# A change to a kernel

A Trainium2 kernel in raw Bass. Each change is traced through the code before it is run; then its result is given, and at the end why.

## The inputs

From the reference program:

~~~python
kernel_name = 'mk_gnn_preln_d2_gnn_r8_f19c20'
~~~

The reference program's inputs, by name, type and shape:

~~~text
x: float32 [6250, 128]
src: int32 [206250]
dst: int32 [206250]
edge_attr_64: float32 [206250, 64]
L0_gnn_W1: float32 [128, 128]
L0_gnn_b1: float32 [128]
L0_gnn_W2: float32 [128, 128]
L0_gnn_b2: float32 [128]
L1_gnn_u: float32 [64, 64]
L1_gnn_w1: float32 [256, 256]
L1_gnn_b1: float32 [256]
L1_gnn_w2: float32 [256, 256]
L1_gnn_b2: float32 [256]
L1_gnn_w3: float32 [256, 128]
L1_gnn_b3: float32 [128]
~~~

## The kernel

This version passes the check below. Parts that the changes do not touch are left out, as marked.

~~~python
from contextlib import ExitStack
import concourse.bass as bass
from concourse import mybir
ALU = mybir.AluOpType
ACT = mybir.ActivationFunctionType
AX = mybir.AxisListType
F32 = mybir.dt.float32
F16 = mybir.dt.float16
I32 = mybir.dt.int32
I16 = mybir.dt.int16
P = 128
N, F = 6250, 128
E = 206250
HI = -(-N // P)
NP = HI * P
TAIL = N - (HI - 1) * P
PN = 2
MV = PN * HI
WP = 4
WN = WP * PN
NW = NP // WN
GW = 8
UW = 4
UP = UW * WP
GU = GW // UW
GN = GW * WN
NG = NW // GW
BG = 7
NB = NG // BG
BN = BG * GN
HG = HI // BG
BP = BN // PN
TP = BP // 2
FETCHES = 2 * NB
AC = 10
AE = P * AC
AT = -(-E // AE)
OVER = AT * AE - E
AH = AT // 2
AW = 44
AQ = 3
AU = 6
# ... lines 43 to 49 stand in the diff
SPLIT = [(k, min(GB, HI - k)) for k in range(0, HI, GB)]
EF = 64
HOT = AQ * AC * AW + EF - AW
EC = E // P
ET = E - P * EC
EDGES = ((P, slice(0, EC)), (ET, slice(EC, EC + 1)))
PADC = 2
EP = E + P * PADC
SB = 7
SR = 150
NSR = E // SR
FAR = 1e6
CLIP = 1000
SC1 = 4096.0
TOP = 16384.0
EPS = 1e-5
ROUNDS = -(-E // P) + 1
AROUNDS = -(-NP // AW)
assert OVER % AC == 0 and 0 < OVER < AE and TURNS * AQ * AU == AT and TC == TURNS - 2 and AU % AS == 0
def build(nc, x, src, dst, attr, W1, b1, W2, b2, u, w1, c1, w2, c2, w3, c3, out):
    with ExitStack() as top:
        def sb(name, shape, dt, ctx=top):
            return ctx.enter_context(nc.sbuf_tensor(name, shape, dt))
        def ps(name, shape, ctx):
            return ctx.enter_context(nc.psum_tensor(name, shape, F32))
        def sem(name, ctx=top):
            return ctx.enter_context(nc.semaphore(name))
        def scratch(name, shape, dt):
            return nc.dram_tensor(name, shape, dt, kind="Internal").ap()
        ql_d = scratch("ql_d", (EP, 2), F32)
        first_d = scratch("first_d", (NP,), F32)
        dis_d = scratch("dis_d", (NP,), F32)
        hT_d = scratch("hT_d", (F, NP), F32)
        h1T_d = scratch("h1T_d", (F, NP), F32)
        adj_d = scratch("adj_d", (P, HI, NP), F16)
        ident = sb("ident", [P, P], F32)
        ones = sb("ones", [1, P], F32)
        dis = sb("dis", [P, HI], F32)
        pstart = sb("pstart", [TP, FETCHES], F32)
        pcode = sb("pcode", [TP, FETCHES], F32)
        rounds_i = sb("rounds_i", [1, 2], I32)
        iota_mv = sb("iota_mv", [P, MV], F16)
        iota_lo = sb("iota_lo", [P, P], F16)
        inv = sb("inv", [P, 1], F32)
        scale2 = sb("scale2", [P, 1], F32)
        inv2 = sb("inv2", [P, 1], F32)
        W1_sb = sb("W1_sb", [P, F], F32)
        agg = sb("agg", [EF, NP + AW], F32)
        b1_sb = sb("b1_sb", [P, 1], F32)
        class Chain:
            def __init__(self, eng, s):
                self.eng, self.s, self.n = eng, s, 0
            def step(self, ins):
                self.n += 1
                ins.then_inc(self.s, 1)
            def wait(self):
                self.eng.wait_ge(self.s, self.n)
            def link(self, ins):
                self.step(ins)
                self.wait()
            def reuse(self, k, depth):
                if k >= depth:
                    self.eng.wait_ge(self.s, self.n - depth + 1)
        start_1 = sb("start1", [TP, FETCHES], F32)
        start_i1 = sb("start_i1", [TP, 2, 2], I32)
# ... lines 115 to 145 left out
        TB = 4
        NT = 4
        CW = NT * P
        BATCH = [(k, min(TB, HI - k)) for k in range(0, HI, TB)]
        def load_nodes(sp, tile, s):
            sp.dma_start(tile[:, 0:HI - 1, :], x[0:(HI - 1) * P, :].rearrange("(c p) f -> p c f", p=P)).then_inc(s, 16)
            sp.dma_start(tile[0:TAIL, HI - 1, :], x[(HI - 1) * P:N, :]).then_inc(s, 16)
# ... lines 153 to 167 left out
        with ExitStack() as ph:
            rows = sb("rows", [P, RB * SB, SR], I32, ph)
# ... lines 170 to 186 left out
            pairT = sb("pairT", [HI, P // PN], F32, ph)
            startT = sb("startT", [FETCHES, TP * PN], F32, ph)
            mxT = sb("mxT", [HI, 1], F32, ph)
            mx = sb("mx", [1, 2], F32, ph)
            most_i = sb("most_i", [1, 1], I32, ph)
            rnd = sb("rnd", [1, 1], F32, ph)
            cap = sb("cap", [1, AROUNDS], F32, ph)
            from_i = sb("from_i", [1, AROUNDS], I32, ph)
            stats = sb("stats1", [P, HI, 6], F32, ph)
            mean_var = sb("mean_var1", [P, HI, 2], F32, ph)
            var, root, tmp, rstd, shift, deg, droot, dtmp, sdis = (sb(f"{n}_x", [P, HI], F32, ph) for n in (
                "var", "root", "tmp", "rstd", "shift", "deg", "droot", "dtmp", "sdis"))
            hT = sb("hT", [P, 2, TB * P], F32, ph)
            square = sb("square", [P, F], F32, ph)
            ones_p = sb("ones_p", [P, 1], F32, ph)
            norm = sb("norm", [P, 1], F32, ph)
            bound = sb("bound", [P, 1], F32, ph)
            arows = sb("arows", [P, AU, AQ, AC, EF], F32, ph)
            hot = sb("ahot", [P, AS, HOT], F32, ph)
            arel = hot[0:AH, :, :].rearrange("q s n -> q (s n)")[:, 0:2 * AE].rearrange("q (t e) -> q t e", t=2)
            relT = sb("relT", [P, AT, AC], F32, ph)
            iota_w = sb("iota_w", [P, AW], F32, ph)
            base_i = sb("base_i", [1, AT], I32, ph)
            at_i = sb("at_i", [1, TURNS], I32, ph)
            base_q = sb("base_q", [AH, 2], F32, ph)
            tp = ps("tp1", [P, 2, 512], ph)
            agg_p = ps("agg_p", [P, AS, 512], ph)
            heads_p = agg_p[:, :, :].rearrange("p b n -> p (b n)")
            small_p = ps("small_p", [P, 2, 512], ph)
            next_p = small_p[:, 0, 0:HI]
            mx_p = small_p[0:1, 0, 64:64 + HI]
            norm_p = ps("norm_p", [P, 1], ph)
            last_p = small_p[0:1, 0, 256:256 + AT]
            firstT_p, nextT_p, disT_p = (small_p[0:HI, 1, k * P:(k + 1) * P] for k in range(3))
            start_p = small_p[0:TP, 1, 3 * P:3 * P + FETCHES]
            s_h = sem("s_h1", ph)
            s_turned = sem("s_turned1", ph)
            s_kept = sem("s_kept1", ph)
            s_hT = [sem(f"s_hT{k}", ph) for k in range(2)]
            s_edges = sem("s_edges", ph)
            s_iota = sem("s_iota", ph)
            s_targets = sem("s_targets", ph)
            s_const = sem("s_const", ph)
            s_codes = sem("s_codes", ph)
            s_pads = sem("s_pads", ph)
            s_stored = sem("s_stored", ph)
            s_heads = sem("s_heads", ph)
            s_heads_f = sem("s_heads_f", ph)
            s_heads_p = sem("s_heads_p", ph)
            s_heads_b = sem("s_heads_b", ph)
            s_counted = sem("s_counted", ph)
            s_row_f = sem("s_row_f", ph)
            s_rows_i = sem("s_rows_i", ph)
            s_rows = [sem(f"s_rows{b}", ph) for b in range(HI // SB)]
            s_recounted = sem("s_recounted", ph)
            s_first = sem("s_first", ph)
            s_small_p = sem("s_small_p", ph)
            s_var = sem("s_var", ph)
            s_next = sem("s_next", ph)
            s_firstT = sem("s_firstT", ph)
            s_first_d = sem("s_first_d", ph)
            s_startT = sem("s_startT", ph)
            s_root = sem("s_root", ph)
            s_mxT = sem("s_mxT", ph)
            s_dis = sem("s_dis", ph)
# ... lines 252 to 258 stand in the diff
            s_base = sem("s_base", ph)
            s_arel = sem("s_arel", ph)
            s_aturned = sem("s_aturned", ph)
            s_akept = sem("s_akept", ph)
            s_rounds = sem("s_rounds", ph)
            s_loaded = [sem(f"s_loaded{k}", ph) for k in range(AU)]
            s_hot = sem("s_hot", ph)
            s_summed = sem("s_summed", ph)
            s_turn = sem("s_turn", ph)
            s_moved = sem("s_moved", ph)
            s_square = sem("s_square", ph)
            s_norm_p = sem("s_norm_p", ph)
            s_norm = sem("s_norm", ph)
            s_bound = sem("s_bound", ph)
            s_pstart = sem("s_pstart", ph)
            s_sdis = sem("s_sdis1", ph)
            s_scaled = sem("s_scaled", ph)
            s_hi = sem("s_hi1", ph)
            s_lo = sem("s_lo1", ph)
            AFILL = [(t, c, min(AK, AC - c)) for t in range(2) for c in range(0, AC, AK)]
            def attr_rounds(eng):
                eng.wait_ge(s_rounds, 1)
                return eng.value_load(rounds_i[0:1, 1:2], min_val=1, max_val=AROUNDS)
            def first_turn(eng, r):
                return eng.value_load(from_i[0:1, bass.ds(r, 1)], min_val=0, max_val=TURNS - 1)
            block = ph.enter_context(nc.Block())
            @block.sync
            def _(sp):
                with nc.allow_non_contiguous_dma(reason="one element of each row or tile, once"):
                    sp.dma_start(adst[0:AH - 1, 1, :], dst[AE - OVER:E - AE].rearrange("(q e) -> q e", e=2 * AE)[:, 0:AE]
                                 ).then_inc(s_adst, 16)
                    sp.dma_start(adst[1:AH, 0, :], dst[2 * AE - OVER:E].rearrange("(q e) -> q e", e=2 * AE)[:, 0:AE]
                                 ).then_inc(s_adst, 16)
                    sp.dma_start(adst[0:1, 0, :], dst[0:AE].rearrange("(q e) -> q e", q=1)).then_inc(s_adst, 16)
                    sp.dma_start(adst[AH - 1:AH, 1, :], dst[E - AE:E].rearrange("(q e) -> q e", q=1)).then_inc(s_adst, 16)
                    sp.dma_start(heads_i[:, :], dst.rearrange("(a r c) -> a r c", a=1, c=SR)[:, :, 0]
                                 ).then_inc(s_heads, 16)
                    sp.dma_start(base_i[:, 1:AT], dst[AE - OVER:E].rearrange("(a t e) -> a t e", a=1, e=AE)[:, :, 0]
                                 ).then_inc(s_base, 16)
                    sp.dma_start(base_i[:, 0:1], dst[0:1].rearrange("(a e) -> a e", a=1)).then_inc(s_base, 16)
                sp.wait_ge(s_const, 7)
                def load_unit(r, i, k):
                    n = (r * TURNS + i) * AU + k
                    if k == 0:
                        at = sp.value_load(at_i[0:1, bass.ds(i, 1)], min_val=0, max_val=E - AE)
                    gate(sp, s_summed, n + 1)
                    for q, m in ((0, 1), (1, AQ - 1)) if k == 0 else ((0, AQ),):
                        first = at if k == 0 and q == 0 else i * (AU * AQ * AE) + ((k * AQ + q) * AE - OVER)
                        sp.dma_start(arows[:, k, q:q + m, :, :].rearrange("p q c f -> p q (c f)"),
                                     attr[bass.ds(first, m * AE), :].rearrange("(q p c) f -> p q (c f)", q=m, p=P)
                                     ).then_inc(s_loaded[k], 16)
                with sp.Fori(0, TURNS - 1) as i:
                    for k in range(AU):
                        load_unit(0, i, k)
                rounds = attr_rounds(sp)
                with sp.Fori(0, rounds) as r:
                    start = first_turn(sp, r)
                    with sp.Fori(start, TURNS) as i:
                        for k in range(AU):
                            load_unit(r, i, k)
                sp.wait_ge(s_stored, 48)
                sp.wait_ge(s_first_d, 32)
                sp.wait_ge(s_w, 32)
            @block.gpsimd
            def _(pool):
# ... lines 324 to 329 left out
                nc.gpsimd.iota(at_i[:, :], [[AU * AQ * AE, TURNS]], base=-OVER, channel_multiplier=0,
# ... lines 331 to 339 left out
                nc.gpsimd.memset(from_i[:, 0:1], TURNS - 1).then_inc(s_const, 1)
# ... lines 341 to 350 left out
                for k in range(HI):
                    if k % SB == 0:
                        pool.wait_ge(s_rows_i, k // SB + 1)
                    if k % SB == 0 and k >= RB * SB:
                        pool.wait_ge(s_recounted, k - (RB - 1) * SB)
                    nc.gpsimd.indirect_dma_start(
                        out=rows[:, k % (RB * SB), :], out_offset=None, in_=dst.rearrange("(r c) -> r c", c=SR),
                        in_offset=bass.IndirectOffsetOnAxis(ap=row_i[:, k:k + 1], axis=0)).then_inc(s_rows[k // SB], 16)
# ... lines 359 to 372 left out
                                               ).then_inc(s_bound, 1)
                pool.wait_ge(s_pstart, 1)
                nc.gpsimd.tensor_copy(start_1[:, :], pstart[:, :]).then_inc(s_start1, 1)
                pool.wait_ge(s_start1, 1)
                pool.wait_ge(s_stored, 48)
                for h in range(2):
                    fetch_codes(pool, start_1, start_i1, ql_1, indices1, fetched1, 0, 0, h)
                subtract_codes(pool, ql_1, fetched1, relative1, 0, 0, 0)
            @block.vector
            def _(dve):
                ch = Chain(dve, s_dve)
                def make_hot(r, i, k):
                    n = (r * TURNS + i) * AU + k
                    dve.wait_ge(s_summed, n + 4)
                    nc.vector.tensor_tensor(
                        hot[:, k % AS, 0:AQ * AC * AW].rearrange("p (e n) -> p e n", n=AW),
                        iota_w[:, :].unsqueeze(1).to_broadcast([P, AQ * AC, AW]),
                        relT[:, bass.ds((i * AU + k) * AQ, AQ), :].rearrange("p q c -> p (q c)")
                        .unsqueeze(2).to_broadcast([P, AQ * AC, AW]), ALU.is_equal).then_inc(s_hot, 1)
                def add_unit(r, i, k):
                    n = (r * TURNS + i) * AU + k
                    at = [dve.value_load(base_i[0:1, bass.ds((i * AU + k) * AQ + q, 1)], min_val=0, max_val=NP)
                          for q in range(AQ)]
                    dve.wait_ge(s_summed, n + (AU + 1))
                    for q in range(AQ):
                        dve.wait_ge(s_moved, n * AQ + (q + AS * AQ))
                        nc.vector.tensor_tensor(agg[:, bass.ds(at[q], AW)], agg[:, bass.ds(at[q], AW)],
                                                agg_p[0:EF, k % AS, q * EF:q * EF + AW], ALU.add).then_inc(s_moved, 1)
                def unit(i, k):
                    if k + 2 < AU:
                        make_hot(0, i, k + 2)
                    else:
                        make_hot(0, i + 1, k + 2 - AU)
                    add_unit(0, i, k)
                nc.vector.memset(h[:, HI - 1, :], 0.0).then_inc(s_pad, 1)
                dve.sem_inc(s_moved, AS * AQ)
                dve.wait_ge(s_iota, 1)
                nc.vector.tensor_scalar(below[:, :], rel[:, :], -1.0, None, ALU.is_equal)
                nc.vector.tensor_scalar(corner[:, :], rel[:, :], float(P - 1), None, ALU.is_equal)
                nc.vector.tensor_scalar(ident[:, :], rel[:, :], 0.0, None, ALU.is_equal).then_inc(s_iota, 1)
                ch.step(nc.vector.memset(inv[:, :], 1.0 / SC1))
                dve.wait_ge(s_heads, 16)
                nc.vector.tensor_copy(heads[:, :], heads_i[:, :]).then_inc(s_heads_f, 1)
                dve.wait_ge(s_adst, 64)
                dve.wait_ge(s_const, 8)
                ch.link(nc.vector.tensor_copy(base_q[:, :], adst[:, :, 0]))
                for t in range(2):
                    nc.vector.tensor_scalar(arel[:, t, :], adst[:, t, :], base_q[:, t:t + 1], None, ALU.subtract
                                            ).then_inc(s_arel, 1)
                dve.wait_ge(s_heads_p, -(-NSR // 512))
                nc.vector.tensor_copy(heads_b[:, :], heads_p[:, 0:NSR]).then_inc(s_heads_b, 1)
                dve.wait_ge(s_targets, 3)
                nc.vector.tensor_scalar(tgt[:, :], tgt[:, :], -0.5, None, ALU.add).then_inc(s_heads_b, 1)
                dve.wait_ge(s_small_p, 2)
                dve.wait_ge(s_const, 8)
                ch.link(nc.vector.tensor_reduce(mx[:, 1:2], last_p[:, :], AX.X, ALU.max))
                ch.link(nc.vector.tensor_scalar(cap[:, :], cap[:, :], mx[:, 1:2], None, ALU.is_le,
                                                ALU.add, accum_out=rnd[:, :]))
                nc.vector.tensor_copy(rounds_i[:, 1:2], rnd[:, :]).then_inc(s_rounds, 1)
                dve.wait_ge(s_akept, len(AFILL))
                ch.link(nc.vector.memset(relT[0:OVER // AC, 1, :], FAR))
                dve.wait_ge(s_base, 32)
                make_hot(0, 0, 0)
                make_hot(0, 0, 1)
# ... lines 437 to 446 stand in the diff
                        ch.wait()
                        for k in range(HI):
# ... lines 449 to 460 stand in the diff
                        ch.wait()
# ... lines 462 to 501 stand in the diff
                        ch.link(nc.vector.tensor_copy(most_i[:, :], mx[:, 0:1]))
                        ch.link(nc.vector.tensor_scalar(rounds_i[:, 0:1], most_i[:, :], P.bit_length() - 1, None,
                                                        ALU.logical_shift_right))
# ... lines 505 to 514 stand in the diff
                        ch_b.link(nc.vector.tensor_tensor(bound[:, :], bound[:, :], b1_sb[:, :], ALU.max))
                        ch_b.link(nc.vector.scalar_tensor_tensor(out=bound[:, :], in0=norm[:, :], scalar=float(F) ** 0.5,
                                                                 in1=bound[:, :], op0=ALU.mult, op1=ALU.add))
                add_unit(0, TC, AU - 2)
                add_unit(0, TC, AU - 1)
                rounds = attr_rounds(dve)
                with dve.Fori(0, rounds) as r:
                    start = first_turn(dve, r)
                    with dve.Fori(start, TURNS) as i:
                        make_hot(r, i, 0)
                        make_hot(r, i, 1)
                        for k in range(AU):
                            if k + 2 < AU:
                                make_hot(r, i, k + 2)
                            add_unit(r, i, k)
                    nc.vector.tensor_scalar(iota_w[:, :], iota_w[:, :], float(AW), None, ALU.add).then_inc(s_turn, 1)
                    nc.vector.tensor_scalar(base_i[:, :], base_i[:, :], AW, NP, ALU.add, ALU.min).then_inc(s_turn, 1)
                    gate(dve, s_turn, r * 2 + 2)
                dve.wait_ge(s_bound, 4)
                ch_b = Chain(dve, s_bound)
                ch_b.n = 4
                ch_b.link(nc.vector.tensor_scalar(inv2[:, :], bound[:, :], 1.0 / TOP, 1e-30, ALU.mult, ALU.max))
                nc.vector.reciprocal(scale2[:, :], inv2[:, :])
# ... lines 538 to 544 stand in the diff
                            act.wait_ge(s_counted, k - CR + 1)
                        nc.scalar.activation(cmp[:, k % CR, :], heads_b[:, :], ACT.Sign, bias=tgt[:, k:k + 1], scale=-1.0,
                                             accum_out=sign[:, k:k + 1]).then_inc(s_counted, 1)
                    act.wait_ge(s_counted, (b + 1) * SB)
                    ks = slice(b * SB, (b + 1) * SB)
                    nc.scalar.activation(row_i[:, ks], sign[:, ks], ACT.Relu, bias=half[:, :], scale=0.5
                                         ).then_inc(s_rows_i, 1)
                    nc.scalar.activation(cnt[:, ks], sign[:, ks], ACT.Relu, bias=half[:, :], scale=0.5
                                         ).then_inc(s_row_f, 1)
                def recount_rows(b):
                    act.wait_ge(s_rows[b], 16 * SB)
                    for k in range(b * SB, (b + 1) * SB):
                        if k >= CR:
                            act.wait_ge(s_recounted, k - CR + 1)
                        nc.scalar.activation(again[:, k % CR, :], rows[:, k % (RB * SB), :], ACT.Sign,
                                             bias=tgt[:, k:k + 1], scale=-1.0, accum_out=sign2[:, k:k + 1]
                                             ).then_inc(s_recounted, 1)
                act.wait_ge(s_adst, 64)
                act.wait_ge(s_heads, 16)
                act.wait_ge(s_pad, 1)
                act.dma_start(W1_sb[:, :], W1).then_inc(s_w, 16)
                with nc.allow_non_contiguous_dma(reason="a bias, one element per partition"):
                    act.dma_start(b1_sb[:, :], b1.rearrange("(p a) -> p a", a=1)).then_inc(s_w, 16)
                for f, (t, c, n) in enumerate(AFILL):
                    act.wait_ge(s_aturned, f + 1)
                    nc.scalar.copy(relT[:, t:AT:2, c:c + n].rearrange("p q c -> p c q"),
                                   tp[:, f % 2, 0:n * AH].rearrange("p (c q) -> p c q", q=AH)
                                   ).then_inc(s_akept, 1)
                act.wait_ge(s_heads_b, 2)
                for b in range(HI // SB):
                    count_rows(b)
# ... lines 576 to 582 stand in the diff
                            act.dma_start(to[:, 0:EC], of[0:P * EC].rearrange("(p c) -> p c", p=P)).then_inc(s_edges, 16)
                            with nc.allow_non_contiguous_dma(reason="the last edges, one per partition"):
                                act.dma_start(to[0:ET, EC:EC + 1], of[P * EC:E].rearrange("(p c) -> p c", c=1)
                                              ).then_inc(s_edges, 16)
                    if b >= 2:
                        recount_rows(b - 2)
                for b in range(HI // SB - 2, HI // SB):
                    recount_rows(b)
                act.wait_ge(s_var, 1)
                nc.scalar.activation(root[:, :], var[:, :], ACT.Sqrt).then_inc(s_root, 1)
                act.wait_ge(s_shift, 1)
                def keep(i):
                    k, n = BATCH[i]
                    act.wait_ge(s_turned, i + 1)
                    if i >= 2:
                        act.wait_ge(s_hT[i % 2], 16 * (i // 2))
                    nc.scalar.copy(hT[:, i % 2, 0:n * P], tp[:, i % 2, 0:n * P]).then_inc(s_kept, 1)
                    act.wait_ge(s_kept, i + 1)
                    act.dma_start(hT_d[:, k * P:(k + n) * P], hT[:, i % 2, 0:n * P]).then_inc(s_hT[i % 2], 16)
                for i, (k, n) in enumerate(BATCH):
                    for c in range(k, k + n):
                        ins = nc.scalar.activation(h[:, c, :], h[:, c, :], ACT.Relu, bias=shift[:, c:c + 1],
                                                   scale=rstd[:, c:c + 1])
                    ins.then_inc(s_h, 1)
                    if i >= 1:
                        keep(i - 1)
                    if i == 4:
                        act.wait_ge(s_var, 2)
                        nc.scalar.activation(droot[:, :], deg[:, :], ACT.Sqrt).then_inc(s_root, 1)
                    if i == 2:
                        act.wait_ge(s_pads, 2)
                        act.wait_ge(s_codes, 2)
                        act.dma_start(ql_d[0:P * EC, :].rearrange("(p c) t -> p (c t)", p=P),
                                      ql[:, 0:EC, :].rearrange("p c t -> p (c t)")).then_inc(s_stored, 16)
                        with nc.allow_non_contiguous_dma(reason="the last edges, one per partition"):
                            act.dma_start(ql_d[P * EC:E, :].rearrange("(p c) t -> p (c t)", c=1),
                                          ql[0:ET, EC, :]).then_inc(s_stored, 16)
                        act.dma_start(ql_d[E:EP, :].rearrange("(p c) t -> p (c t)", p=P), qlpad[:, :]
                                      ).then_inc(s_stored, 16)
                keep(len(BATCH) - 1)
                def scale(q):
                    k, n = SPLIT[q]
                    if q >= 2:
                        act.wait_ge(s_lo, q - 1)
                    for c in range(n):
                        ins = nc.scalar.activation(scaled[:, q % 2, c, :], h[:, k + c, :], ACT.Identity,
                                                   scale=sdis[:, k + c:k + c + 1])
                    ins.then_inc(s_scaled, 1)
                    act.wait_ge(s_scaled, q + 1)
                    nc.scalar.copy(g_hi[:, k:k + n, :], scaled[:, q % 2, 0:n, :]).then_inc(s_hi, 1)
                act.wait_ge(s_norm_p, 1)
                nc.scalar.activation(norm[:, :], norm_p[:, :], ACT.Sqrt).then_inc(s_norm, 1)
                act.wait_ge(s_stored, 48)
                act.wait_ge(s_sdis, 1)
                for q in range(len(SPLIT)):
                    scale(q)
                for q in range(2):
                    act.wait_ge(s_hT[q], 16 * len(BATCH[q::2]))
            @block.tensor
            def _(pe):
                pe.sem_inc(s_summed, AU)
                def sum_unit(r, i, k):
                    n = (r * TURNS + i) * AU + k
                    gate(pe, s_loaded[k], (r * TURNS + i + 1) * (32 if k == 0 else 16))
                    gate(pe, s_hot, n + 1)
                    gate(pe, s_moved, n * AQ + AQ)
                    for q in range(AQ):
                        for c in range(AC):
                            e = (q * AC + c) * AW
                            ins = nc.tensor.matmul(agg_p[0:EF, k % AS, q * EF:(q + 1) * EF], arows[:, k, q, c, :],
                                                   hot[:, k % AS, e:e + EF], start=(c == 0), stop=(c == AC - 1))
                    ins.then_inc(s_summed, 1)
                def sum_turns(a, b):
                    with pe.Fori(a, b) as i:
                        for k in range(AU):
                            sum_unit(0, i, k)
                def turn_nodes(i):
                    k, n = BATCH[i]
                    pe.wait_ge(s_h, i + 1)
                    if i >= 2:
                        pe.wait_ge(s_kept, i - 1)
                    for c in range(n):
                        ins = nc.tensor.transpose(tp[:, i % 2, c * P:(c + 1) * P], h[:, k + c, :], ident[:, :])
                    ins.then_inc(s_turned, 1)
                pe.wait_ge(s_iota, 3)
                pe.wait_ge(s_heads_f, 1)
                for a in range(0, NSR, 512):
                    part = slice(a, min(a + 512, NSR))
                    nc.tensor.matmul(heads_p[:, part], ones[:, :], heads[:, part], start=True, stop=True
                                     ).then_inc(s_heads_p, 1)
                for f, (t, c, n) in enumerate(AFILL):
                    pe.wait_ge(s_arel, t + 1)
                    if f >= 2:
                        pe.wait_ge(s_akept, f - 1)
                    for k in range(n):
                        ins = nc.tensor.transpose(tp[:, f % 2, k * AH:(k + 1) * AH],
                                                  arel[:, t, :].rearrange("q (p c) -> q c p", c=AC)[:, c + k, :],
                                                  ident[0:AH, 0:AH])
                    ins.then_inc(s_aturned, 1)
                for t in range(2):
                    nc.tensor.transpose(last_p[:, t * AH:(t + 1) * AH], arel[:, t, AE - 1:AE], ident[0:AH, 0:AH]
                                        ).then_inc(s_small_p, 1)
# ... lines 685 to 708 stand in the diff
                        pe.wait_ge(s_startT, 16)
# ... lines 710 to 716 stand in the diff
                    with pe.Fori(start, TURNS) as i:
                        for k in range(AU):
                            sum_unit(r, i, k)
        operand_ctx.close()
        def load_rounds(eng):
            return eng.value_load(rounds_i[0:1, 0:1], min_val=1, max_val=ROUNDS)
        def aggregate(layer, total):
            with ExitStack() as ph:
                start, start_i, ql = start_1, start_i1, ql_1
                code = sb(f"code{layer}", [P, 2, 2, BP, 2], F16, ph)
                st = sb(f"st{layer}", [P, 2, GU, UP, P], F16, ph)
                adj = adj_all[:, 0:2 * HI * BN].rearrange("p (b h n) -> p b h n", b=2, h=HI)
                mv = adj_all[:, 2 * HI * BN:2 * HI * BN + 2 * GU * UP * MV].rearrange(
                    "p (b u w n) -> p b u w n", b=2, u=GU, w=UP)
                win_p = ps(f"win_p{layer}", [P, 4, 512], ph)
                dense_p = ps(f"dense_p{layer}", [P, 2, 512], ph)
                code_p = ps(f"code_p{layer}", [P, 2, 2, TP], ph)
                if layer == 1:
                    s_start, indices, fetched, relative = s_start1, indices1, fetched1, relative1
                else:
                    s_start, indices, relative = (sem(f"{n}{layer}", ph) for n in ("s_start", "indices", "relative"))
                    fetched = [sem(f"fetched{layer}_{h}", ph) for h in range(2)]
                turned = sem(f"turned{layer}", ph)
                codes_ready = sem(f"codes_ready{layer}", ph)
                hot_ready = sem(f"hot_ready{layer}", ph)
                built = sem(f"built{layer}", ph)
                evicted = sem(f"evicted{layer}", ph)
                saved = sem(f"saved{layer}", ph)
                dense_done = sem(f"dense_done{layer}", ph)
                taken = sem(f"taken{layer}", ph)
                zeroed = sem(f"zeroed{layer}", ph)
                block = ph.enter_context(nc.Block())
                def either(eng, build):
                    rounds = load_rounds(eng)
                    if layer == 1:
                        build(eng, rounds)
                    else:
                        with eng.If(rounds > 1):
                            build(eng, rounds)
                        with eng.Else():
                            eng.sem_inc(s_gate, 1)
                @block.gpsimd
                def _(pool):
                    def fetch(r, i, h):
                        gate(pool, turned, r * NB + i * 2 + (h + 1))
                        fetch_codes(pool, start, start_i, ql, indices, fetched, r, i, h)
                    def subtract(r, i, h):
                        subtract_codes(pool, ql, fetched, relative, r, i, h)
                    def next_round(r):
                        nc.gpsimd.tensor_scalar(start[:, :], start[:, :], float(P), float(E), ALU.add, ALU.min
                                                ).then_inc(s_start, 1)
                        gate(pool, s_start, r + 2)
                    def build_first(pool, rounds):
                        nc.gpsimd.memset(total[:, :], 0.0).then_inc(zeroed, 1)
                        with pool.Fori(0, rounds) as r:
                            with pool.Fori(0, NB // 2 - 1) as i:
                                fetch(r, i + 1, 0)
                                subtract(r, i, 1)
                                fetch(r, i + 1, 1)
                                subtract(r, i + 1, 0)
                            subtract(r, NB // 2 - 1, 1)
                            next_round(r)
                            fetch(r + 1, 0, 0)
                            fetch(r + 1, 0, 1)
                            subtract(r + 1, 0, 0)
# ... lines 782 to 935 left out
        def first_layer_end(total):
            with ExitStack() as ph:
# ... lines 938 to 956 left out
                def _(sp):
                    def store(i):
                        k, n = BATCH[i]
# ... lines 960 to 962 left out
                    for i, (k, n) in enumerate(BATCH):
# ... lines 964 to 973 left out
                    for i in range(len(BATCH)):
                        store(i)
                    sp.wait_ge(s_adj, 16 * BG)
                    sp.wait_ge(s_out, 16 * len(BATCH))
                @block.gpsimd
                def _(pool):
                    for i, (k, n) in enumerate(BATCH):
# ... lines 981 to 984 left out
                def _(dve):
                    ch = Chain(dve, s_dve)
                    ch.link(nc.vector.tensor_scalar(sdis[:, :], dis[:, :], scale2[:, 0:1], None, ALU.mult))
                    def mix(i):
                        k, n = BATCH[i]
# ... lines 990 to 996 left out
                    def low(i):
                        k, n = BATCH[i]
# ... lines 999 to 1005 left out
                    for i in range(len(BATCH) + LATE):
                        if i < len(BATCH):
# ... lines 1008 to 1011 left out
                def _(act):
                    def high(i):
                        k, n = BATCH[i]
# ... lines 1015 to 1019 left out
                    for i, (k, n) in enumerate(BATCH):
# ... lines 1021 to 1025 left out
                    high(len(BATCH) - 1)
                @block.tensor
                def _(pe):
                    def turn(i):
                        k, n = BATCH[i]
# ... lines 1031 to 1037 left out
                    for i, (k, n) in enumerate(BATCH):
# ... lines 1039 to 1045 left out
                    turn(len(BATCH) - 1)
        def second_layer_and_mlp():
# ... lines 1048 to 1055 left out
            with ExitStack() as ph:
# ... lines 1057 to 1135 left out
                def _(sp):
# ... lines 1137 to 1148 left out
                    def program(sp, one_round):
                        def load(i, h, n):
# ... lines 1151 to 1171 left out
                            else:
                                sp.wait_ge(s_pad, 1)
                                sp.dma_start(xt[0:TAIL, h, 0, :], x[(HI - 1) * P:N, :]).then_inc(small_ready[h], 16)
# ... lines 1175 to 1184 left out
                def _(pool):
# ... lines 1186 to 1192 left out
                    pool.dma_start(out[(HI - 1) * P:N, :], xt[0:TAIL, 0, 0, :]).then_inc(stored[0], 16)
# ... lines 1194 to 1433 left out
~~~

## The check

Each version is built for the chip and then run in the instruction-level simulator with its race detector on. The run must end, and the outputs must be finite and agree with the reference within bounds. A version can fail by a data race, a semaphore race, a deadlock, NaN or inf, wrong values, a read of memory that it has not written, or a refusal by the build. The simulator fills memory that was never written with NaN and refuses most reads of bytes that still belong to an earlier tile.

## Change 1, to the kernel above

~~~diff
--- before.py
+++ after.py
@@ -43,7 +43,7 @@
 AS = 3
 AK = 512 // AH
 TURNS = AT // (AQ * AU)
-TA, TB_, TC_, TC = 2, 3, 7, 7
+TA, TB_, TC_, TC = 2, 3, 8, 7
 RB = 4
 CR = 3
 GB = 5
@@ -252,7 +252,7 @@
             s_disT = sem("s_disT", ph)
             s_dve = sem("s_dve", ph)
             s_pad = sem("s_pad1", ph)
-            s_x = sem("s_x1", ph)
+            s_x = [sem(f"s_x{k}", ph) for k in range(4)]
             s_shift = sem("s_shift", ph)
             s_w = sem("s_w1", ph)
             s_adst = sem("s_adst", ph)
@@ -437,10 +437,11 @@
                 with dve.Fori(0, TA) as i:
                     for k in range(AU):
                         unit(i, k)
-                dve.wait_ge(s_x, 80)
                 for m in range((TURNS - 1 - TA) * AU - 2):
                     unit(TA + m // AU, m % AU)
                     if m < HI // SB:
+                        last = min((m * SB + SB - 1) // 12, 3)
+                        dve.wait_ge(s_x[last], 32 if last == 3 else 16)
                         for k in range(m * SB, (m + 1) * SB):
                             ch.step(nc.vector.bn_stats(stats[:, k, :], h[:, k, :]))
                     elif m == 7:
@@ -449,12 +450,12 @@
                             ch.step(nc.vector.bn_aggr(mean_var[:, k, :], stats[:, k, :]))
                         ch.wait()
                         nc.vector.tensor_scalar(var[:, :], mean_var[:, :, 1], EPS, None, ALU.add).then_inc(s_var, 1)
-                    elif m == 14:
+                    elif m == 17:
                         dve.wait_ge(s_root, 1)
                         inverse_root(ch, rstd[:, :], root[:, :], var[:, :], tmp[:, :])
                         nc.vector.scalar_tensor_tensor(out=shift[:, :], in0=mean_var[:, :, 0], scalar=-1.0,
                                                        in1=rstd[:, :], op0=ALU.mult, op1=ALU.mult).then_inc(s_shift, 1)
-                    elif m == 15:
+                    elif m == 18:
                         dve.wait_ge(s_edges, 64)
                         for n, c in EDGES:
                             ch.step(nc.vector.tensor_scalar(hi_i[0:n, c], src_i[0:n, c], 7, None, ALU.logical_shift_right))
@@ -462,40 +463,40 @@
                         for n, c in EDGES:
                             ch.step(nc.vector.tensor_scalar(src_i[0:n, c], src_i[0:n, c], P - 1, None, ALU.bitwise_and))
                         ch.wait()
-                    elif m == 16:
+                    elif m == 19:
                         for n, c in EDGES:
                             ch.step(nc.vector.tensor_copy(ql[0:n, c, 1], src_i[0:n, c]))
                             nc.vector.scalar_tensor_tensor(out=ql[0:n, c, 0], in0=dst_i[0:n, c], scalar=float(HI),
                                                            in1=hi_i[0:n, c], op0=ALU.mult, op1=ALU.add
                                                            ).then_inc(s_codes, 1)
                         ch.wait()
-                    elif m == 17:
+                    elif m == 20:
                         dve.wait_ge(s_recounted, HI)
                         ch.link(nc.vector.tensor_scalar(cnt2[:, :], sign2[:, :], 0.5, SR / 2.0, ALU.mult, ALU.add))
                         nc.vector.scalar_tensor_tensor(out=cnt[:, 0:HI], in0=cnt[:, 0:HI], scalar=float(SR),
                                                        in1=cnt2[:, :], op0=ALU.mult, op1=ALU.add).then_inc(s_first, 1)
-                    elif m == 19:
+                    elif m == 22:
                         dve.wait_ge(s_small_p, 4)
                         nc.vector.tensor_copy(next_sb[:, :], next_p[:, :]).then_inc(s_next, 1)
                         dve.wait_ge(s_next, 1)
                         ch.link(nc.vector.tensor_tensor(deg[:, :], next_sb[:, :], cnt[:, 0:HI], ALU.subtract))
                         nc.vector.tensor_scalar(deg[:, :], deg[:, :], 1.0, 1.0, ALU.add, ALU.max).then_inc(s_var, 1)
-                    elif m == 20:
+                    elif m == 23:
                         dve.wait_ge(s_var, 2)
                         dve.wait_ge(s_root, 2)
                         inverse_root(ch, dis[:, :], droot[:, :], deg[:, :], dtmp[:, :])
                         dve.sem_inc(s_dis, 1)
-                    elif m == 21:
+                    elif m == 24:
                         dve.wait_ge(s_small_p, 6)
                         nc.vector.tensor_copy(firstT[:, :], firstT_p[:, :]).then_inc(s_firstT, 1)
                         dve.wait_ge(s_firstT, 1)
                         ch.link(nc.vector.tensor_tensor(pairT[:, :], nextT_p[:, PN - 1:P:PN], firstT[:, 0:P:PN],
                                                         ALU.subtract))
                         nc.vector.tensor_reduce(mxT[:, :], pairT[:, :], AX.X, ALU.max).then_inc(s_mxT, 1)
-                    elif m == 23:
+                    elif m == 26:
                         dve.wait_ge(s_small_p, 7)
                         nc.vector.tensor_copy(disT[:, :], disT_p[:, :]).then_inc(s_disT, 1)
-                    elif m == 24:
+                    elif m == 27:
                         dve.wait_ge(s_small_p, 8)
                         ch.link(nc.vector.tensor_reduce(mx[:, 0:1], mx_p[:, :], AX.X, ALU.max))
                         ch.link(nc.vector.tensor_scalar(mx[:, 0:1], mx[:, 0:1], float(P - 1), None, ALU.add))
@@ -505,10 +506,10 @@
                         dve.wait_ge(s_w, 32)
                         nc.vector.tensor_tensor(square[:, :], W1_sb[:, :], W1_sb[:, :], ALU.mult).then_inc(s_square, 1)
                         nc.vector.memset(ones_p[:, :], 1.0).then_inc(s_square, 1)
-                    elif m == 26:
+                    elif m == 29:
                         dve.wait_ge(s_small_p, 9)
                         nc.vector.tensor_copy(pstart[:, :], start_p[:, :]).then_inc(s_pstart, 1)
-                    elif m == 28:
+                    elif m == 31:
                         dve.wait_ge(s_norm, 1)
                         ch_b = Chain(dve, s_bound)
                         ch_b.link(nc.vector.tensor_scalar(bound[:, :], b1_sb[:, :], -1.0, None, ALU.mult))
@@ -538,7 +539,7 @@
             @block.scalar
             def _(act):
                 def load_nodes_part(a, b):
-                    act.dma_start(h[:, a:b, :], x[a * P:b * P, :].rearrange("(c p) f -> p c f", p=P)).then_inc(s_x, 16)
+                    act.dma_start(h[:, a:b, :], x[a * P:b * P, :].rearrange("(c p) f -> p c f", p=P)).then_inc(s_x[a // 12], 16)
                 def count_rows(b):
                     for k in range(b * SB, (b + 1) * SB):
                         if k >= CR:
@@ -576,7 +577,7 @@
                     if b < 4:
                         load_nodes_part(b * 12, b * 12 + 12)
                     if b == 3:
-                        act.dma_start(h[0:TAIL, HI - 1, :], x[(HI - 1) * P:N, :]).then_inc(s_x, 16)
+                        act.dma_start(h[0:TAIL, HI - 1, :], x[(HI - 1) * P:N, :]).then_inc(s_x[3], 16)
                         act.wait_ge(s_arel, 2)
                         act.wait_ge(s_heads_p, -(-NSR // 512))
                         for to, of in ((dst_i, dst), (src_i, src)):
@@ -685,24 +686,24 @@
                 sum_turns(0, TB_)
                 for m in range((TB_ - TA) * AU, (TC_ - TA) * AU):
                     sum_unit(0, TA + m // AU, m % AU)
-                    if 15 <= m < 15 + len(BATCH):
-                        turn_nodes(m - 15)
-                    if m == 18:
+                    if 18 <= m < 18 + len(BATCH):
+                        turn_nodes(m - 18)
+                    if m == 21:
                         pe.wait_ge(s_first, 1)
                         nc.tensor.matmul(next_p[:, :], below[:, :], cnt[:, 0:HI], start=True, stop=False)
                         nc.tensor.matmul(next_p[:, :], corner[:, :], cnt[:, 1:HI + 1], start=False, stop=True
                                          ).then_inc(s_small_p, 2)
                         nc.tensor.transpose(firstT_p[:, :], cnt[:, 0:HI], ident[:, :]).then_inc(s_small_p, 1)
-                    elif m == 20:
+                    elif m == 23:
                         pe.wait_ge(s_next, 1)
                         nc.tensor.transpose(nextT_p[:, :], next_sb[:, :], ident[:, :]).then_inc(s_small_p, 1)
-                    elif m == 22:
+                    elif m == 25:
                         pe.wait_ge(s_dis, 1)
                         pe.wait_ge(s_mxT, 1)
                         nc.tensor.transpose(disT_p[:, :], dis[:, :], ident[:, :]).then_inc(s_small_p, 1)
-                    elif m == 23:
+                    elif m == 26:
                         nc.tensor.transpose(mx_p[:, :], mxT[:, :], ident[0:HI, 0:HI]).then_inc(s_small_p, 1)
-                    elif m == 25:
+                    elif m == 28:
                         pe.wait_ge(s_square, 2)
                         nc.tensor.matmul(norm_p[:, :], square[:, :], ones_p[:, :], start=True, stop=True
                                          ).then_inc(s_norm_p, 1)
@@ -710,7 +711,6 @@
                         pe.wait_ge(s_disT, 1)
                         nc.tensor.transpose(start_p[:, :], startT[:, 0:TP * PN:PN], ident[0:FETCHES, 0:FETCHES]
                                             ).then_inc(s_small_p, 1)
-                sum_turns(TC_, TURNS - 1)
                 rounds = attr_rounds(pe)
                 with pe.Fori(0, rounds) as r:
                     start = first_turn(pe, r)
~~~

### Trace

1. The diff, hunk by hunk.
 - Constants: `TC_` goes from 7 to 8.
 - `s_x`: one semaphore becomes four, `s_x0` to `s_x3`.
 - Vector: `dve.wait_ge(s_x, 80)` is removed, and a wait on `s_x[last]` is added before each group of seven `bn_stats` on `h`.
 - Vector: branches m = 14 to 28 move to m = 17 to 31. They touch `small_p` in two PSUM banks, `shift`, `ql`, `cnt`, `deg`, `dis`, `pstart` and `bound`.
 - Scalar: the loads of `h` increment `s_x[a // 12]`, and the tail load increments `s_x[3]`.
 - Tensor: the side work moves by 3, and `turn_nodes` starts at m = 18.
 - Tensor: `sum_turns(TC_, TURNS - 1)` is removed.

2. Constants. HI = 49, AE = 1280 and AT = 162, so OVER = 1110. AH = 81, AQ = 3, AU = 6, TURNS = 9. The assert requires TC = 7 = TURNS - 2, and TC is still 7. It does not test TC_.

3. Does PE still sum every turn once? `sum_turns(0, TB_)` covers turns 0, 1 and 2. The unrolled loop is now `range(6, 36)`: m = 6 gives turn 3 unit 0, m = 20 gives turn 5 unit 2, and m = 35 gives turn 7 unit 5. Before, the loop stopped at turn 6 and `sum_turns(7, 8)` did turn 7. Turns 0 to 7 are covered either way, and `from_i[:, 0:1]` = 8 starts round 0 at turn 8. The removed loop carried only `sum_unit` waits, which the unrolled units carry too.

4. Does Vector match? Its Fori does turns 0 and 1. The m loop has `(9 - 1 - 2) * 6 - 2` = 34 trips, up to m = 33, which is turn 7 unit 3 and makes hot unit 5. Then `add_unit(0, TC, 4)` and `add_unit(0, TC, 5)` finish turn 7. The highest side branch, m = 31, lies below 34, so `s_bound` still gets its increments. On PE, the 13 batches use m = 18 to 30 and the last small job uses m = 28, all below 36.

5. Which `s_x` semaphore covers which rows of `h`? The calls are `load_nodes_part(b * 12, b * 12 + 12)` for b = 0 to 3, so `a // 12` is 0, 1, 2, 3. The tail adds 16 to `s_x[3]`. The totals are 16, 16, 16 and 32. Every wait asks for the full total of its semaphore, so no partial DMA count can satisfy one. This agrees with the Trainium skill's DMA page, where only the full increment means landed data.

6. Rows read per trip:
 - m = 0: rows 0 to 6, last = 0.
 - m = 1: rows 7 to 13, last = 13 // 12 = 1. Rows 7 to 11 belong to load 0, which the same engine awaited at m = 0.
 - m = 2: rows 14 to 20, last = 1.
 - m = 3: rows 21 to 27, last = 2. Rows 21 to 23 were awaited under index 1.
 - m = 4: rows 28 to 34, last = 2.
 - m = 5: rows 35 to 41, last = 3, wait 32. Row 35 is in load 2, awaited at m = 3.
 - m = 6: rows 42 to 48, last = min(4, 3) = 3, wait 32, tail included.
 Partitions 106 to 127 of row 48 come from Vector's own memset, and Scalar awaits `s_pad` before any load. No row is read ahead of its load.

7. Did the removed wait of 80 protect anything else? Scalar's Relu rewrites `h` after `s_shift`, which Vector raises at m = 17. By then it has awaited all four semaphores and, at m = 7, the `bn_stats` through `ch.wait()`. Scalar is thus ordered after the loads and the reads. Part of gpsimd's code is left out, so an old use of `s_x` there cannot be checked; no printed use of the old single semaphore remains.

8. Can the new waits hang? Scalar issues load b after `count_rows(b)`, and load 3 also follows `recount_rows(0)` and `recount_rows(1)`. Those need `s_rows_i`, gpsimd's gathers, and `s_heads_b`, which Vector raised before any unit. No printed wait there needs a Vector trip m. The old wait came even earlier and for all five loads, so the new ones demand less at each point. PE may stall three units ahead meanwhile, but Scalar's loads do not need PE after its start-up work.

9. Lead between PE and Vector. `gate(pe, s_moved, n * AQ + AQ)` with 9 pre-added requires adds through n - 3. Hot n is made in Vector's trip n - 2. Vector's add m needs sum m. So Vector's side job at m may wait on PE jobs at up to m, and PE's job at m may wait on Vector jobs at up to m.

10. The small jobs in that light:
 - Vector 20 raises `s_first`; PE 21 awaits it and brings `s_small_p` from 2 to 4, then 5.
 - Vector 22 awaits 4 and raises `s_next`; PE 23 awaits that, giving 6.
 - Vector 24 awaits 6 and raises `s_mxT`; PE 25 awaits it and Vector 23's `s_dis`, giving 7.
 - Vector 26 awaits 7; PE 26 gives 8; Vector 27 awaits 8 and raises `s_square`.
 - PE 28 awaits `s_square`, `s_startT` and Vector 26's `s_disT`, giving 9; Vector 29 awaits 9.
 Each waits backwards or on the same index in one direction, so no cycle forms. The part that fills `startT` is left out; its source `firstT` appears at Vector 24, four before PE 28, the same distance as 21 to 25 before.

11. Batches. `turn_nodes(0)` at PE 18 needs `s_h` 1, hence `s_shift` from Vector 17, which needs only sum 17. Scalar at i = 2 waits `s_codes` 2 from Vector 19; PE 20 needs `s_h` 3, raised before that wait. PE 21 needs `s_h` 4, and Vector 19 does not need PE 21. Scalar at i = 4 waits `s_var` 2 from Vector 22. PE 22 needs `s_h` 5, raised beforehand, and Vector 22 needs `s_small_p` 4 from PE 21 plus sum 22. PE 23 needs `s_h` 6, which follows. Vector 23 needs `s_root` 2 from i = 4, whose `keep(3)` needs PE 21. This closes.

12. End of the batches. `keep(12)` needs `s_turned` 13 from PE 30. Scalar then takes the norm from PE 28 and raises `s_norm`, awaited by Vector 31. PE 30 needs hot 30 from Vector 28 and `s_kept` 11. Vector at 31 holds back nothing PE 30 needs. This closes too.

13. PSUM collisions. Bank 1 of `small_p`: Vector reads `firstT_p` and `nextT_p` at 24, and PE's next write there, at 25, awaits `s_mxT`. The `disT_p` read ends in `s_disT` before `start_p` is written. Bank 0: the `next_p` read at Vector 22 precedes `mx_p` at PE 26, since PE 23 awaited `s_next`. `tp` halves alternate under `s_kept`. Every guard moved with its access.

14. Semaphores grow by three, and the printed phase holds roughly 80, under the 256 on the core, of which some are reserved. The new names do not repeat a printed name.

15. Weighing. Coverage of turns is exact, the load waits cover every row, and all side jobs moved by the same three units. The riskiest new access is `bn_stats` on rows 35 to 41 at m = 5, closed by `dve.wait_ge(s_x[last], 32 if last == 3 else 16)` together with the wait on `s_x[2]` at m = 3. The forecast is that the version passes.

Verdict before the run: it passes the check (chance of passing: 93 in 100).

### Result

The version passed the check. It also gave the right result on a Trainium2 chip.

## Why change 1 passed

A near version failed with a semaphore race:

~~~text
SemaphoreRace: DVE (I-1123) waits for semaphore $146 s_x1 >= 16, which can be met by Activation (I-3583) (incremented it to 16) and also by Activation (I-3650) (incremented it to 80): on hardware the wait may pass after either.
~~~

From that version to this one:

~~~diff
--- before.py
+++ after.py
@@ -253,5 +253,5 @@
             s_dve = sem("s_dve", ph)
             s_pad = sem("s_pad1", ph)
-            s_x = sem("s_x1", ph)
+            s_x = [sem(f"s_x{k}", ph) for k in range(4)]
             s_shift = sem("s_shift", ph)
             s_w = sem("s_w1", ph)
@@ -441,5 +441,6 @@
                     unit(TA + m // AU, m % AU)
                     if m < HI // SB:
-                        dve.wait_ge(s_x, 80 if m == HI // SB - 1 else 16 * ((m * SB + SB - 1) // 12 + 1))
+                        last = min((m * SB + SB - 1) // 12, 3)
+                        dve.wait_ge(s_x[last], 32 if last == 3 else 16)
                         for k in range(m * SB, (m + 1) * SB):
                             ch.step(nc.vector.bn_stats(stats[:, k, :], h[:, k, :]))
@@ -539,5 +540,5 @@
             def _(act):
                 def load_nodes_part(a, b):
-                    act.dma_start(h[:, a:b, :], x[a * P:b * P, :].rearrange("(c p) f -> p c f", p=P)).then_inc(s_x, 16)
+                    act.dma_start(h[:, a:b, :], x[a * P:b * P, :].rearrange("(c p) f -> p c f", p=P)).then_inc(s_x[a // 12], 16)
                 def count_rows(b):
                     for k in range(b * SB, (b + 1) * SB):
@@ -577,5 +578,5 @@
                         load_nodes_part(b * 12, b * 12 + 12)
                     if b == 3:
-                        act.dma_start(h[0:TAIL, HI - 1, :], x[(HI - 1) * P:N, :]).then_inc(s_x, 16)
+                        act.dma_start(h[0:TAIL, HI - 1, :], x[(HI - 1) * P:N, :]).then_inc(s_x[3], 16)
                         act.wait_ge(s_arel, 2)
                         act.wait_ge(s_heads_p, -(-NSR // 512))
~~~

The `bn_stats` reads of `h` already stood in the unit trips; the change replaces the one wait for all five loads ahead of them, `dve.wait_ge(s_x, 80)`, by a wait per group of seven rows. The easy break is to keep one semaphore and wait for less than its total while nothing orders the loads' increments.

The near version did that. At m = 0 it waited for 16 of `s_x`, although all five loads of `h` add to that semaphore. The message names this wait (`s_x1 >= 16`), which could be met by I-3583, the increment to 16, and also by I-3650, the increment to 80, likely the tail load. The Trainium skill's DMA page gives the chip's reason: a DMA's 16 comes from engines that finish independently, so with several DMAs in flight on one semaphore, 16 does not show that the first has landed.

Here `s_x[a // 12]` gives loads 0, 1 and 2 a semaphore each. Load 3 and the tail share `s_x[3]`, and `dve.wait_ge(s_x[last], 32 if last == 3 else 16)` asks for the full total, which only both together reach. Rows that straddle loads are covered by order on Vector: row 35 lies in load 2, awaited at m = 3, and rows 36 to 41 need `s_x[3]` at m = 5.

The side jobs from m = 14 on Vector and from m = 15 on PE moved by three, and `TC_ = 8` unrolls turn 7, which the removed `sum_turns(TC_, TURNS - 1)` used to do.

The trace in hindsight. The forecast was right. Step 5 decided it, with step 6 for the rows: every wait asks for its semaphore's full total. Four statements are wrong.
- Step 8, "load 3 also follows `recount_rows(0)` and `recount_rows(1)`": at b = 3 the load is issued before `recount_rows(1)`, so only `recount_rows(0)` precedes it.
- Step 11, "which needs only sum 17": the branch m = 17 also has `dve.wait_ge(s_root, 1)`.
- Step 14, "roughly 80": the printed list of that phase makes 71 with the four `s_x`.
- Step 15, "all side jobs moved by the same three units": the `bn_stats` groups at m = 0 to 6 and the branch m = 7 stayed where they were.

Steps 7 and 10 left open unprinted uses of `s_x` and the filling of `startT`; the simulator pass clears both for the checker, and the correct chip run agrees with it.

To carry over. When one wait for all of several DMAs is split into earlier partial waits, check that each wait asks for the full total of its own semaphore, or that every increment it does not count is ordered after the wait or after the increments it counts, and that rows straddling two loads are covered by an earlier wait on the same engine.
